# A change to a kernel

A Trainium2 kernel in raw Bass. Each change is traced through the code before it is run; then its result is given, and at the end why.

## The inputs

From the reference program:

~~~python
kernel_name = 'mk_flamingo_gated_d2_seqx_r8_f4d450'
~~~

The reference program's inputs, by name, type and shape:

~~~text
x: float32 [8, 56, 256]
ctx_2048: float32 [8, 1500, 256]
mask_1xSxS2_ff0: float32 [1, 56, 1500]
mask_BxS2_ik0: int32 [8, 1500]
g_xattn: float32 [2]
g_ffn: float32 [2]
L0_xattn_Wq: float32 [256, 2048]
L0_xattn_bq: float32 [2048]
L0_xattn_Wk: float32 [256, 512]
L0_xattn_bk: float32 [512]
L0_xattn_Wv: float32 [256, 512]
L0_xattn_bv: float32 [512]
L0_xattn_Wo: float32 [2048, 256]
L0_xattn_qn_w: float32 [128]
L0_xattn_kn_w: float32 [128]
L0_ffn_w_gate: float32 [1024, 256]
L0_ffn_w_up: float32 [1024, 256]
L0_ffn_w_down: float32 [256, 1024]
L1_xattn_Wq: float32 [256, 256]
L1_xattn_bq: float32 [256]
L1_xattn_Wk: float32 [256, 256]
L1_xattn_bk: float32 [256]
L1_xattn_Wv: float32 [256, 256]
L1_xattn_bv: float32 [256]
L1_xattn_Wo: float32 [256, 256]
L1_xattn_bo: float32 [256]
L1_xattn_ln_gamma: float32 [256]
L1_xattn_ln_beta: float32 [256]
L1_xattn_residual_scale: float32 []
L1_ffn_sw1: float32 [2, 256, 176]
L1_ffn_sb1: float32 [2, 176]
L1_ffn_sw2: float32 [2, 176, 256]
L1_ffn_sb2: float32 [2, 256]
L1_ffn_rw1: float32 [32, 256, 176]
L1_ffn_rb1: float32 [32, 176]
L1_ffn_rw2: float32 [32, 176, 256]
L1_ffn_rb2: float32 [32, 256]
L1_ffn_router_w: float32 [256, 32]
L1_ffn_router_b: float32 [32]
~~~

## The kernel

This version passes the check below. Parts that the changes do not touch are left out, as marked.

~~~python
import math
from contextlib import ExitStack
import concourse.bass as bass
from concourse import mybir
ALU = mybir.AluOpType
ACT = mybir.ActivationFunctionType
AX = mybir.AxisListType
F32 = mybir.dt.float32
F32R = mybir.dt.float32r
BF16 = mybir.dt.bfloat16
I32 = mybir.dt.int32
B, S, H = 8, 56, 256
# ... lines 13 to 17 left out
NT = T // TT
# ... lines 19 to 23 left out
NH, NKV, HD = 16, 4, 128
QG = NH // NKV * S
# ... lines 26 to 42 left out
    def link(self, ins):
        ins.then_inc(self.sem, 1)
        self.n += 1
        self.eng.wait_ge(self.sem, self.base + self.n)
def query_phase(nc, sem, keep, nxt, x_in, wq_in, bq_in, qw_in, kw_in, ident_in, q_scratch):
    with ExitStack() as ctx:
        sb = lambda name, shape, dt=F32: ctx.enter_context(nc.sbuf_tensor(name, shape, dt))
        x, ident, mhalf = keep["x"], keep["ident"], keep["mhalf"]
        wq = sb("wq", [P, KC, NH * HD])
        bq = sb("bq", [TT, NH * HD])
# ... lines 53 to 55 left out
        stats = sb("qa_stats", [TT, NT, 6])
        mv = sb("qa_mv", [TT, NT, 2])
        var = sb("qa_var", [TT, NT])
        rstd = sb("qa_rstd", [TT, NT])
        xn = sb("qa_xn", [TT, NT, H])
        xnT = sb("qa_xnT", [P, KC, T])
        q = sb("qa_q", [TT, NT, NH * HD])
        sq = sb("qa_sq", [TT, 2, 512])
        ssq = sb("qa_ssq", [TT, NT, NH])
        qvar = sb("qa_qvar", [TT, NT, NH])
        qr = sb("qa_qr", [TT, NT, NH])
        qT = sb("qa_qT", [P, 2, 2, NH, S])
# ... lines 68 to 70 left out
        dve_chain, var_ready, rstd_ready, xn_ready, xt_done, xt_copied = (sem(n) for n in (
# ... lines 72 to 93 left out
        def _(pool):
            pool.memset(mhalf[:, :], -0.5).then_inc(mhalf_set, 1)
            pool.wait_ge(mhalf_set, 1)
            pool.wait_ge(var_ready, 1)
            pool.tensor_tensor(rstd[:, :], var[:, :], mhalf[:TT, 0:NT], ALU.pow).then_inc(rstd_ready, 1)
            for t in range(NT):
                pool.wait_ge(qvar_ready, t + 1)
                pool.tensor_tensor(qr[:, t, :], qvar[:, t, :], mhalf[:TT, 0:NH], ALU.pow).then_inc(qr_ready, 1)
# ... lines 102 to 120 left out
        def _(pe):
            pe.wait_ge(loaded_id, 16)
            for t in range(NT):
                pe.wait_ge(xn_ready, t + 1)
                wait_for(pe, xt_copied, t - 1)
                for c in range(KC):
                    mm = pe.transpose(ps[t % 2][:, c * TT:(c + 1) * TT], xn[:, t, c * P:(c + 1) * P],
# ... lines 128 to 153 left out
        def _(dve):
            ch = Chain(dve, dve_chain)
            dve.wait_ge(loaded_x, 16)
            for t in range(NT):
                last = dve.bn_stats(stats[:, t, :], x[:, t, :])
            ch.link(last)
            for t in range(NT):
                last = dve.bn_aggr(mv[:, t, :], stats[:, t, :])
            ch.link(last)
            dve.tensor_scalar(var[:, :], mv[:, :, 1], 1e-5, None, ALU.add).then_inc(var_ready, 1)
            dve.wait_ge(rstd_ready, 1)
            for t in range(NT):
                dve.tensor_scalar(xn[:, t, :], x[:, t, :], mv[:, t, 0:1], rstd[:, t:t + 1],
                                  ALU.subtract, ALU.mult).then_inc(xn_ready, 1)
# ... lines 168 to 205 left out
def attention0_inputs(sem, sb, place, place_w, ctx_in, mask_in, wk_in, bk_in, wv_in, bv_in):
# ... lines 207 to 234 left out
    def split_low(dve):
# ... lines 236 to 238 left out
        for pc in range(2):
            cols = slice(pc * PW, (pc + 1) * PW)
# ... lines 241 to 245 left out
def attention0_phase(nc, sem, keep, pre, load_next, load_weights, ctx_in, q_scratch, o_scratch):
    with ExitStack() as ctx:
# ... lines 248 to 271 left out
        q_raw = sb("b_q", [P, NH * S])
        q_hi = [sb(f"b_q_hi{i}", [P, NH * S], F32R) for i in range(2)]
        q_lo = [sb(f"b_q_lo{i}", [P, NH * S], F32R) for i in range(2)]
        oT = sb("b_oT", [P, NH, 2, S])
# ... lines 276 to 531 left out
        def _(dve):
            def split(b, pc, par):
                dve.wait_ge(ctx_hi, b * PIECES + pc + 1)
                cols = slice(pc * PW, (pc + 1) * PW)
# ... lines 536 to 557 left out
            def keys_low(unit, i):
                b, g, _ = unit
                dve.wait_ge(kt_hi_ready, (b * NKV + g) * QUADS + i + 1)
                cols = slice(i * QW, (i + 1) * QW)
# ... lines 562 to 582 left out
            def outputs(u, g, par, pair):
# ... lines 584 to 586 left out
                dve.tensor_scalar(oT[:, g * NH // NKV:(g + 1) * NH // NKV, par, :],
# ... lines 588 to 639 left out
def layer_norm(dve, ch, x, stats, mv, var, var_ready, rstd_ready, rstd, out, out_ready, base, tiles=range(NT)):
    ts = slice(tiles[0], tiles[-1] + 1)
    for t in tiles:
        last = dve.bn_stats(stats[:, t, :], x[:, t, :])
    ch.link(last)
    for t in tiles:
        last = dve.bn_aggr(mv[:, t, :], stats[:, t, :])
    ch.link(last)
    dve.tensor_scalar(var[:, ts], mv[:, ts, 1], 1e-5, None, ALU.add).then_inc(var_ready, 1)
    dve.wait_ge(rstd_ready, base + 1)
    for t in tiles:
        dve.tensor_scalar(out[:, t, :], x[:, t, :], mv[:, t, 0:1], rstd[:, t:t + 1],
                          ALU.subtract, ALU.mult).then_inc(out_ready, 1)
def ffn0_phase(nc, sem, keep, wo_loaded, o_first_loaded, o_stored, w_loaded, nxt, o_scratch, gates_in, identb_in, had_in, wq1_in, bq1_in):
    with ExitStack() as ctx:
        sb = lambda name, shape, dt=F32: ctx.enter_context(nc.sbuf_tensor(name, shape, dt))
        x, ident, mhalf, gate = keep["x"], keep["ident"], keep["mhalf"], keep["gate"]
        q1T = keep["q1T"]
        oT = [keep["o_first"]] + [sb(f"c_oT{t}", [P, NH, TT]) for t in range(1, NT)]
        wo = keep["wo"]
        w_raw = keep["w_raw"]
        w3 = sb("c_w_ternary", [P, 3, 2048], BF16)
        wabs = sb("c_w_abs", [P, 4])
        wmean = sb("c_w_mean", [P, 4])
        wscale = sb("c_w_scale", [P, 4])
        ones = sb("c_ones", [P, P])
        gate_raw = sb("c_gate_raw", [P, 4])
        identb = sb("c_identb", [P, P], BF16)
        identf = sb("c_had", [P, P])
        stats = sb("c_stats", [TT, NT, 6])
        mv = sb("c_mv", [TT, NT, 2])
        var = sb("c_var", [TT, NT])
        rstd = sb("c_rstd", [TT, NT])
        xn = sb("c_xn", [TT, NT, H])
        amax = sb("c_amax", [TT, 2, NT])
        arec = sb("c_arec", [TT, 2, NT])
        ascale = sb("c_ascale", [TT, 2, NT])
        deq = sb("c_deq", [TT, 3, NT])
        xq = sb("c_xq", [TT, NT, H], BF16)
        xqT = sb("c_xqT", [P, NT, KC, TT], BF16)
        sg = sb("c_silu", [TT, NT, 2, 512])
        inter = sb("c_inter", [TT, NT, F0])
        iT = sb("c_interT", [P, NT, FC0, TT])
        u = [sb(f"c_had{i}", [TT, NT, FC0, P]) for i in range(1)]
        xq_t = u[0][:, :, 0:KC, :].rearrange("p t c d -> p t (c d)")
        zq = sb("c_zq", [TT, NT, F0], BF16)
        zT = sb("c_zT", [P, NT, FC0, TT], BF16)
        xnT = sb("c_xnT", [P, KC, T])
        wq1 = sb("c_wq1", [P, KC, H])
        bq1 = sb("c_bq1", [P, KC])
        ps = [ctx.enter_context(nc.psum_tensor(f"c_ps{i}", [P, 512], F32)) for i in range(8)]
        o_loaded = [o_first_loaded] + [sem(f"c_o_loaded{t}") for t in range(1, NT)]
        (c_loaded, gates_loaded) = (sem(n) for n in (
            "c_others_loaded", "c_gates_loaded"))
        (chain, gate_ready, wabs_ready, wsum_done, w_ready, wo_done) = (sem(n) for n in (
            "c_chain", "c_gate_ready", "c_wabs_ready", "c_wsum_done", "c_w_ready", "c_wo_done"))
        had_summed = sem("c_had_summed")
        (var_ready, rstd_ready, xn_ready, xq_ready, xqt_done, xqt_copied, gu_done, silu_done, inter_ready) = (
            sem(n) for n in ("c_var_ready", "c_rstd_ready", "c_xn_ready", "c_xq_ready", "c_xqT_done", "c_xqT_copied",
                             "c_gate_up_done", "c_silu_done", "c_inter_ready"))
        (it_done, it_copied, had_done, had_copied, zq_ready, zt_done, zt_copied, down_done, xnt_done, xnt_copied,
         q1_done, q1_copied) = (sem(n) for n in (
            "c_interT_done", "c_interT_copied", "c_had_done", "c_had_copied", "c_zq_ready", "c_zT_done",
            "c_zT_copied", "c_down_done", "c_xnT_done", "c_xnT_copied", "c_q1_done", "c_q1_copied"))
        block = ctx.enter_context(nc.Block())
        @block.sync
        def _(sp):
            for t in range(NT):
                if t > 0:
                    sp.wait_ge(o_stored, 16 * (t + 2))
                    sp.dma_start(oT[t][:, :, :], o_scratch[t].rearrange("p (h s) -> p h s", h=NH)).then_inc(o_loaded[t], 16)
                if t == 0:
                    sp.dma_start(gate_raw[:, :], gates_in.partition_broadcast(P)).then_inc(gates_loaded, 16)
            sp.dma_start(identb[:, :], identb_in).then_inc(c_loaded, 16)
            sp.dma_start(identf[:, :], had_in).then_inc(c_loaded, 16)
            sp.dma_start(wq1[:, :, :], wq1_in.rearrange("(c p) n -> p c n", p=P)).then_inc(c_loaded, 16)
            sp.dma_start(bq1[:, :], bq1_in).then_inc(c_loaded, 16)
            sp.wait_ge(wo_done, 1)
            nxt["load"](sp)
        def butterflies(eng, ch, t):
            eng.wait_ge(had_copied, 2 * t + 2)
            a, b = u[0][:, t], inter[:, t, :].rearrange("p (c d) -> p c d", d=P)
            for w in (4, 2, 1):
                av, bv_ = (v.rearrange("p (g two w) d -> p g two (w d)", two=2, w=w) for v in (a, b))
                eng.tensor_tensor(bv_[:, :, 0], av[:, :, 0], av[:, :, 1], ALU.add)
                ch.link(eng.tensor_tensor(bv_[:, :, 1], av[:, :, 0], av[:, :, 1], ALU.subtract))
# ... lines 726 to 734 stand in the diff
        @block.scalar
        def _(act):
            act.wait_ge(gates_loaded, 16)
            act.activation(gate[:, :], gate_raw[:, :], ACT.Tanh).then_inc(gate_ready, 1)
            act.wait_ge(w_loaded, 48)
            for k in range(3):
                act.activation(w3[:, k, :], w_raw[:, k, :], ACT.Abs,
                               accum_out=wabs[:, k:k + 1]).then_inc(wabs_ready, 1)
            def tokens_to_columns(tiles):
                for t in tiles:
# ... lines 745 to 754 stand in the diff
                                   scale=deq[:, 0, t:t + 1]).then_inc(silu_done, 1)
            for t in range(NT):
                for n in range(2):
                    act.wait_ge(it_done, 2 * t + n + 1)
                    act.copy(iT[:, t, 4 * n:4 * n + 4, :],
                             ps[2 * t + n][:, 0:4 * TT].rearrange("p (c s) -> p c s", c=4)).then_inc(it_copied, 1)
            for t in range(NT):
                for n in range(2):
                    act.wait_ge(had_done, 2 * t + n + 1)
                    act.mul(u[0][:, t, 4 * n:4 * n + 4, :].rearrange("p c d -> p (c d)"), ps[2 * t + n][:TT, :],
                            float(F0) ** -0.5).then_inc(had_copied, 1)
            for t in range(NT):
                act.wait_ge(zt_done, t + 1)
                act.copy(zT[:, t, :, :], ps[2 * t].bitcast(BF16)[:, 0:FC0 * TT].rearrange("p (c s) -> p c s", c=FC0)
                         ).then_inc(zt_copied, 1)
            act.wait_ge(wo_done, NT)
            nxt["split_high"](act)
            for t in range(NT):
                act.wait_ge(xnt_done, t + 1)
                act.copy(xnT[:, :, t * TT:(t + 1) * TT], ps[2 * t][:, 0:KC * TT].rearrange("p (c s) -> p c s", c=KC)
                         ).then_inc(xnt_copied, 1)
        @block.tensor
        def _(pe):
            pe.wait_ge(wo_loaded, 16)
# ... lines 779 to 785 stand in the diff
                                   start=h == 0, stop=h == NH - 1)
                mm.then_inc(wo_done, 1)
            pe.wait_ge(c_loaded, 64)
            def tokens_to_columns(tiles):
                for t in tiles:
                    pe.wait_ge(xq_ready, t + 1)
                    for c in range(KC):
# ... lines 793 to 803 stand in the diff
                    else:
                        pe.wait_ge(inter_ready, t + 1)
                    for k in range(2):
                        for c in range(KC):
                            mm = pe.matmul(ps[2 * t + k][:TT, :], xqT[:, t, c, :],
                                           w3[:, k, c * F0 + n * 512:c * F0 + (n + 1) * 512],
                                           start=c == 0, stop=c == KC - 1)
                    mm.then_inc(gu_done, 1)
            for t in range(NT):
                pe.wait_ge(inter_ready, NT + t + 1)
                for n in range(2):
                    for j in range(4):
                        c = 4 * n + j
                        mm = pe.transpose(ps[2 * t + n][:, j * TT:(j + 1) * TT], inter[:, t, c * P:(c + 1) * P],
                                          ident[:TT, :TT])
                    mm.then_inc(it_done, 1)
            for t in range(NT):
                pe.wait_ge(it_copied, 2 * t + 2)
                for n in range(2):
                    for j in range(4):
                        mm = pe.matmul(ps[2 * t + n][:TT, j * P:(j + 1) * P], iT[:, t, 4 * n + j, :], identf[:, :],
                                       start=True, stop=True)
                    mm.then_inc(had_done, 1)
            pe.wait_ge(w_ready, 3)
            for t in range(NT):
                pe.wait_ge(zq_ready, t + 1)
                for c in range(FC0):
                    mm = pe.transpose(ps[2 * t].bitcast(BF16)[:, c * TT:(c + 1) * TT], zq[:, t, c * P:(c + 1) * P],
                                      identb[:TT, :TT])
                mm.then_inc(zt_done, 1)
                pe.wait_ge(zt_copied, t + 1)
                for c in range(FC0):
                    mm = pe.matmul(ps[2 * t + 1][:TT, 0:H], zT[:, t, c, :], w3[:, 2, c * H:(c + 1) * H],
                                   start=c == 0, stop=c == FC0 - 1)
                mm.then_inc(down_done, 1)
            for t in range(NT):
                pe.wait_ge(xn_ready, NT + t + 1)
                for c in range(KC):
                    mm = pe.transpose(ps[2 * t][:, c * TT:(c + 1) * TT], xn[:, t, c * P:(c + 1) * P], ident[:TT, :TT])
                mm.then_inc(xnt_done, 1)
            pe.wait_ge(xnt_copied, NT)
            for o in range(KC):
                for c in range(KC):
                    mm = pe.matmul(ps[2 * o][:, 0:T], wq1[:, c, o * P:(o + 1) * P], xnT[:, c, :],
                                   start=c == 0, stop=c == KC - 1)
                mm.then_inc(q1_done, 1)
        @block.vector
        def _(dve):
            ch = Chain(dve, chain)
            def ternary(k):
                ch.link(dve.tensor_scalar(w_raw[:, k, :], w_raw[:, k, :], wscale[:, k:k + 1], BIG, ALU.mult, ALU.add))
                ch.link(dve.tensor_scalar(w_raw[:, k, :], w_raw[:, k, :], BIG, 1.0, ALU.subtract, ALU.min))
                dve.tensor_scalar(w3[:, k, :], w_raw[:, k, :], -1.0, None, ALU.max).then_inc(w_ready, 1)
            dve.memset(ones[:, :], 1.0).then_inc(wabs_ready, 1)
            dve.wait_ge(gate_ready, 1)
            def scales(n, src, tiles):
                ts = slice(tiles[0], tiles[-1] + 1)
                for t in tiles:
                    last = dve.tensor_reduce(amax[:, n, t:t + 1], src(t), AX.X, ALU.max, apply_absolute_value=True)
                ch.link(last)
                ch.link(dve.tensor_scalar(amax[:, n, ts], amax[:, n, ts], 1e-5, None, ALU.max))
                ch.link(dve.reciprocal(arec[:, n, ts], amax[:, n, ts]))
                ch.link(dve.tensor_scalar(ascale[:, n, ts], arec[:, n, ts], 128.0, None, ALU.mult))
            def residual(t):
                dve.wait_ge(wo_done, t + 1)
                return dve.scalar_tensor_tensor(out=x[:, t, :], in0=ps[2 * t][:TT, 0:H], scalar=gate[:TT, 0:1],
                                                in1=x[:, t, :], op0=ALU.mult, op1=ALU.add)
            def unscale(tiles):
                ts = slice(tiles[0], tiles[-1] + 1)
                for k in range(2):
                    last = dve.tensor_scalar(deq[:, k, ts], amax[:, 0, ts], 1.0 / 128, wmean[:TT, k:k + 1],
                                             ALU.mult, ALU.mult)
                return last
            def quantised(n, tiles):
# ... lines 878 to 905 stand in the diff
                    dve.scalar_tensor_tensor(out=inter[:, t, n * 512:(n + 1) * 512], in0=ps[2 * t + 1][:TT, :],
                                             scalar=deq[:, 1, t:t + 1], in1=sg[:, t, n, :],
                                             op0=ALU.mult, op1=ALU.mult).then_inc(inter_ready, 1)
            ternary(2)
            ch.link(dve.tensor_scalar(wmean[:, 3:4], wmean[:, 2:3], gate[:, 2:3], 1.0 / 128, ALU.mult, ALU.mult))
            for t in range(NT):
                if t < NT - 1:
                    butterflies(dve, ch, t)
                else:
                    dve.wait_ge(had_summed, 3)
                scales(1, lambda t: inter[:, t, :], range(t, t + 1))
                dve.tensor_scalar(deq[:, 2, t:t + 1], amax[:, 1, t:t + 1], wmean[:TT, 3:4], None, ALU.mult)
                ch.link(dve.tensor_scalar(u[0][:, t].rearrange("p c d -> p (c d)"), inter[:, t, :],
                                          ascale[:, 1, t:t + 1], BIG, ALU.mult, ALU.add))
                dve.tensor_scalar(zq[:, t, :], u[0][:, t].rearrange("p c d -> p (c d)"), BIG, 127.0,
                                  ALU.subtract, ALU.min).then_inc(zq_ready, 1)
            for t in range(NT):
                dve.wait_ge(down_done, t + 1)
# ... lines 924 to 930 stand in the diff
                dve.wait_ge(q1_done, o + 1)
                dve.tensor_scalar(q1T[:, o, :], ps[2 * o][:, 0:T], bq1[:, o:o + 1], None, ALU.add).then_inc(q1_copied, 1)
            dve.wait_ge(q1_copied, KC)
PC1, CP1 = 3, 4
W1 = CP1 * CH
def attention1_inputs(sem, sb, place, ctx_in, mask_in, wk_in, bk_in, wv_in, bv_in, eye8_in, eye4_in):
    t = {"wkv": sb("d_wkv", [P, 2, KC, H]), "raw": place("d_ctx", NH * H, [2, KC, W1]), "w_loaded": sem("d_w_loaded"),
         "whi": sb("d_whi", [P, 2, KC, H], F32R), "wlo": sb("d_wlo", [P, 2, KC, H], F32R),
         "chi": place("d_ctx_hi", 0, [2, KC, W1], F32R), "clo": place("d_ctx_lo", 2 * KC * W1, [2, KC, W1], F32R),
         "bk": sb("d_bk", [P, KC]), "bv": sb("d_bv", [GW, NG1]), "eye8": sb("d_eye8", [P, 8]),
         "eye4": sb("d_eye4", [GW, HPG]), "mask_i": sb("d_mask_i", [CH, B, NC], I32), "m_loaded": sem("d_misc_loaded"),
         "w_hi": sem("d_w_hi"), "ctx_hi": sem("d_ctx_hi"), "ctx_lo": sem("d_ctx_lo"),
         "ctx_loaded": [sem(f"d_ctx_loaded{i}") for i in range(2)]}
    def load(sp):
        for k, w in enumerate((wk_in, wv_in)):
            sp.dma_start(t["wkv"][:, k], w.rearrange("(c p) n -> p c n", p=P)).then_inc(t["w_loaded"], 16)
        for pc in range(2):
            sp.dma_start(t["raw"][:, pc], ctx_in[0, :, pc * W1:(pc + 1) * W1].rearrange("(c p) s -> p c s", p=P)
                         ).then_inc(t["ctx_loaded"][pc], 16)
        for name, src in (("bk", bk_in), ("bv", bv_in), ("eye8", eye8_in), ("eye4", eye4_in)):
            sp.dma_start(t[name][:, :], src).then_inc(t["m_loaded"], 16)
        sp.dma_start(t["mask_i"][:, :, :], mask_in).then_inc(t["m_loaded"], 16)
    def split_high(act):
        act.wait_ge(t["w_loaded"], 32)
        act.copy(t["whi"][:, :, :, :], t["wkv"][:, :, :, :]).then_inc(t["w_hi"], 1)
        for pc in range(2):
            act.wait_ge(t["ctx_loaded"][pc], 16)
            act.copy(t["chi"][:, pc], t["raw"][:, pc]).then_inc(t["ctx_hi"], 1)
    def split_low(dve):
        dve.wait_ge(t["w_hi"], 1)
        dve.tensor_tensor(t["wlo"][:, :, :, :], t["wkv"][:, :, :, :], t["whi"].bitcast(F32)[:, :, :, :], ALU.subtract)
        for pc in range(2):
            dve.wait_ge(t["ctx_hi"], pc + 1)
            dve.tensor_tensor(t["clo"][:, pc], t["raw"][:, pc], t["chi"][:, pc].bitcast(F32), ALU.subtract
                              ).then_inc(t["ctx_lo"], 1)
    t["load"], t["split_high"], t["split_low"] = load, split_high, split_low
    return t
def attention1_phase(nc, sem, keep, place_w, pre, load_next, ctx_in):
    with ExitStack() as ctx:
        sb = lambda name, shape, dt=F32: ctx.enter_context(nc.sbuf_tensor(name, shape, dt))
        q1T, o1T = keep["q1T"], keep["o1T"]
        HW = 8 * S
        VW = GW + 2
        STEPS = 2 * NC
        HALF_AT = (0, 4, 8, 12, 16, 20)
        RECIPS = ((0, 2), (2, 4), (4, 6), (6, 7), (7, 8))
        AHEAD = 3
        whi, wlo, raw, chi, clo, ctx_loaded, w_hi, ctx_hi, ctx_lo = (
            pre[n] for n in ("whi", "wlo", "raw", "chi", "clo", "ctx_loaded", "w_hi", "ctx_hi", "ctx_lo"))
        bk, bv, eye8, eye4, mask_i, m_loaded = (pre[n] for n in ("bk", "bv", "eye8", "eye4", "mask_i", "m_loaded"))
        att = place_w("d_attend", 2 * KC * S2, [B, NC])[:CH]
        e_scale = sb("d_exp_scale", [CH, B, NC])
        e_bias = sb("d_exp_bias", [CH, B, NC])
        esc = sb("d_exp_scale_now", [CH, 2, NC])
        ebi = sb("d_exp_bias_now", [CH, 2, NC])
        k_hi = [place_w("d_kT_hi0", 0, [KC, S2], F32R), sb("d_kT_hi1", [P, KC, S2], F32R)]
        k_lo = [place_w("d_kT_lo0", KC * S2, [KC, S2], F32R), sb("d_kT_lo1", [P, KC, S2], F32R)]
        v_hi = [sb(f"d_v_hi{i}", [CH, NC, NG1, VW], F32R) for i in range(2)]
        v_lo = [sb(f"d_v_lo{i}", [CH, NC, NG1, VW], F32R) for i in range(2)]
        q1_hi = sb("d_q1_hi", [P, KC, T], F32R)
        q1_lo = q1T
        q_hi = [sb(f"d_q_hi{i}", [P, 2, 8, S], F32R) for i in range(2)]
        q_lo = [sb(f"d_q_lo{i}", [P, 2, 8, S], F32R) for i in range(2)]
        p = [sb(f"d_p{i}", [CH, HW]) for i in range(3)]
        p_hi = [sb(f"d_p_hi{i}", [CH, HW], F32R) for i in range(3)]
        p_lo = [sb(f"d_p_lo{i}", [CH, HW], F32R) for i in range(3)]
        ones = sb("d_ones", [P, GW])
        consts = sb("d_one_zero", [CH, 2, NC * NG1])
        den = sb("d_den", [P, NG1, HPG * S])
        o_m = sb("d_o_masked", [GW, NG1, HPG, S])
        d_m = sb("d_den_masked", [GW, NG1, HPG, S])
        dsum = sb("d_sums", [GW, NG1, T])
        bank = lambda name: ctx.enter_context(nc.psum_tensor(name, [P, 512], F32))
        ps_s = [bank(f"d_ps_s{i}") for i in range(4)]
        ps_r = [ps_s[2], ps_s[3]]
        ps_k, ps_v = bank("d_ps_k"), bank("d_ps_v")
        ps_o = [bank(f"d_ps_o{i}") for i in range(2)]
        prep, now_ready, q_ready, chain = (sem(n) for n in (
            "d_prepared", "d_now_ready", "d_q_ready", "d_chain"))
        (k_done, khi_ready, k_split, v_done, vhi_ready, v_split, s_done, exp_done, p_clipped, phi_ready,
# ... lines 1011 to 1043 left out
        def _(pool):
# ... lines 1045 to 1060 left out
            def finish(ch, n):
                b0, b1 = RECIPS[n]
                cols = slice(b0 * S, b1 * S)
# ... lines 1064 to 1215 left out
        def _(dve):
# ... lines 1217 to 1220 left out
            def half_out(b, par, h):
                pc, half = h // 2, h % 2
                dve.wait_ge(khi_ready, 6 * b + h + 1)
                cols = slice(pc * W1, (pc + 1) * W1)
# ... lines 1225 to 1254 left out
            def recip(n):
                cols = slice(RECIPS[n][0] * S, RECIPS[n][1] * S)
# ... lines 1257 to 1319 left out
def experts_phase(nc, sem, keep, pre, rw_in, rb_in, w1_in, b1_in, w2_in, b2_in, out):
# ... lines 1321 to 1326 left out
    with ExitStack() as ctx:
# ... lines 1328 to 1338 left out
        stats = sb("e_stats", [TT, NT, 6])
        mv = sb("e_mv", [TT, NT, 2])
        var = sb("e_var", [TT, NT])
        rstd = sb("e_rstd", [TT, NT])
        xn = sb("e_xn", [TT, NT, H])
# ... lines 1344 to 1372 left out
        (r_loaded, sent_set, var_ready, rstd_ready, xn_ready, wo_done, chain,
         xnt_done, xnt_copied, lg_done, max_ready, exp_done, gates_ready, gates_used, gt_copied,
         x_ready, stored) = (sem("e_" + n) for n in (
            "router_loaded", "sentinels_set", "var_ready", "rstd_ready",
            "xn_ready", "wo_done", "chain", "xnT_done", "xnT_copied", "logits_done", "max_ready", "exp_done",
# ... lines 1378 to 1407 left out
        def _(pool):
# ... lines 1409 to 1411 left out
            for n in range(2):
                pool.wait_ge(var_ready, n + 1)
                pool.tensor_tensor(rstd[:, :], var[:, :], mhalf[:TT, 0:NT], ALU.pow).then_inc(rstd_ready, 1)
# ... lines 1415 to 1462 left out
        def _(pe):
# ... lines 1464 to 1469 left out
            for t in range(NT):
                pe.wait_ge(xn_ready, t + 1)
                for c in range(KC):
                    mm = pe.transpose(ps[t][:, c * TT:(c + 1) * TT], xn[:, t, c * P:(c + 1) * P], ident[:TT, :TT])
# ... lines 1474 to 1524 left out
        def _(dve):
# ... lines 1526 to 1543 left out
            for t in range(NT):
# ... lines 1545 to 1554 left out
                last = dve.bn_stats(stats[:, t, :], dt)
            ch.link(last)
            for t in range(NT):
                last = dve.bn_aggr(mv[:, t, :], stats[:, t, :])
            ch.link(last)
            dve.tensor_scalar(var[:, :], mv[:, :, 1], 1e-5, None, ALU.add).then_inc(var_ready, 1)
            for t in range(NT):
                last = dve.scalar_tensor_tensor(out=dn[:, t, :], in0=d[:, t, :], scalar=mv[:, t, 0:1], in1=gamma[:, :],
                                                op0=ALU.subtract, op1=ALU.mult)
            ch.link(last)
            dve.wait_ge(rstd_ready, 1)
            for t in range(NT):
                last = dve.scalar_tensor_tensor(out=dn[:, t, :], in0=dn[:, t, :], scalar=rstd[:, t:t + 1], in1=beta[:, :],
# ... lines 1568 to 1571 left out
            layer_norm(dve, ch, x, stats, mv, var, var_ready, rstd_ready, rstd, xn, xn_ready, 1)
# ... lines 1573 to 1635 left out
def flamingo_program(nc, a, out):
    with ExitStack() as ctx:
# ... lines 1638 to 1649 left out
        place = shared_area(nc, sb, "area", max(2 * KC * S2, NH * H + 2 * KC * W1))
        place_w = shared_area(nc, sb, "area_w", max(3 * KC * NKV * 2 * HD, 3 * KC * F0, 2 * KC * S2 + B * NC))
        keep["w_raw"] = place_w("w_raw", 0, [3, KC * F0])
        keep["wo"] = place("wo", 0, [NH, H])
        keep["o_first"] = place("o_first", NH * H, [NH, TT])
        q_scratch = nc.dram_tensor("q_scratch", [B, P, NH, S], F32).ap()
        o_scratch = nc.dram_tensor("o_scratch", [NT, P, NH * TT], F32).ap()
        with ExitStack() as ctx0:
# ... lines 1658 to 1663 left out
            def load_output_product(sp):
# ... lines 1665 to 1667 left out
                sp.dma_start(keep["o_first"][:, :, :], o_scratch[0].rearrange("p (h s) -> p h s", h=NH)
# ... lines 1669 to 1738 left out
~~~

## The check

Each version is built for the chip and then run in the instruction-level simulator with its race detector on. The run must end, and the outputs must be finite and agree with the reference within bounds. A version can fail by a data race, a semaphore race, a deadlock, NaN or inf, wrong values, a read of memory that it has not written, or a refusal by the build. The simulator fills memory that was never written with NaN and refuses most reads of bytes that still belong to an earlier tile.

## Change 1, to the kernel above

~~~diff
--- before.py
+++ after.py
@@ -726,9 +726,9 @@
                 a, b = b, a
         @block.gpsimd
         def _(pool):
-            for n in range(3):
+            for n in range(4):
                 pool.wait_ge(var_ready, n + 1)
-                ts = (slice(0, NT // 2), slice(NT // 2, NT), slice(0, NT))[n]
+                ts = (slice(0, 2), slice(2, 3), slice(3, NT), slice(0, NT))[n]
                 pool.tensor_tensor(rstd[:, ts], var[:, ts], mhalf[:TT, ts], ALU.pow).then_inc(rstd_ready, 1)
                 if n == 1:
                     butterflies(pool, Chain(pool, had_summed), NT - 1)
@@ -745,10 +745,10 @@
                     act.wait_ge(xqt_done, t + 1)
                     act.copy(xqT[:, t, :, :], ps[2 * t].bitcast(BF16)[:, 0:KC * TT].rearrange("p (c s) -> p c s", c=KC)
                              ).then_inc(xqt_copied, 1)
-            tokens_to_columns(range(NT // 2))
+            tokens_to_columns(range(NT - 1))
             for n in range(2):
                 for t in range(NT):
-                    if n == 0 and t == NT // 2:
+                    if n == 0 and t == NT - 1:
                         tokens_to_columns(range(t, NT))
                     act.wait_ge(gu_done, n * NT + t + 1)
                     act.activation(sg[:, t, n, :], ps[2 * t][:TT, :], ACT.Silu,
@@ -779,7 +779,7 @@
             for t in range(NT):
                 pe.wait_ge(o_loaded[t], 16)
                 for h in range(NH):
-                    if t == NT - 2 and h == 3 * NH // 4:
+                    if t == 1 and h == 0:
                         pe.wait_ge(wabs_ready, 4)
                         pe.matmul(ps[7][:, 0:3], ones[:, :], wabs[:, 0:3], start=True, stop=True).then_inc(wsum_done, 1)
                     mm = pe.matmul(ps[2 * t][:TT, 0:H], oT[t][:, h, :], wo[:, h, :],
@@ -793,11 +793,11 @@
                         mm = pe.transpose(ps[2 * t].bitcast(BF16)[:, c * TT:(c + 1) * TT], xq[:, t, c * P:(c + 1) * P],
                                           identb[:TT, :TT])
                     mm.then_inc(xqt_done, 1)
-            tokens_to_columns(range(NT // 2))
+            tokens_to_columns(range(NT - 1))
             pe.wait_ge(w_ready, 2)
             for n in range(2):
                 for t in range(NT):
-                    if n == 0 and t == NT // 2:
+                    if n == 0 and t == NT - 1:
                         tokens_to_columns(range(t, NT))
                     if n == 0:
                         pe.wait_ge(xqt_copied, t + 1)
@@ -878,28 +878,24 @@
                 layer_norm(dve, ch, x, stats, mv, var, var_ready, rstd_ready, rstd, xn, xn_ready, n, tiles)
                 dve.wait_ge(xn_ready, tiles[-1] + 1)
                 scales(0, lambda t: xn[:, t, :], tiles)
-                if n == 1:
-                    ch.link(unscale(tiles))
+                ch.link(unscale(tiles))
                 for t in tiles:
                     last = dve.tensor_scalar(xq_t[:, t, :], xn[:, t, :], ascale[:, 0, t:t + 1], BIG, ALU.mult, ALU.add)
                 ch.link(last)
                 for t in tiles:
                     dve.tensor_scalar(xq[:, t, :], xq_t[:, t, :], BIG, 127.0, ALU.subtract, ALU.min).then_inc(xq_ready, 1)
-            halves = range(0, NT // 2), range(NT // 2, NT)
-            for t in halves[0]:
-                last = residual(t)
-            ch.link(last)
-            quantised(0, halves[0])
+            residual(0)
             dve.wait_ge(wsum_done, 1)
             ch.link(dve.tensor_scalar(wmean[:, 0:3], ps[7][:, 0:3], 1.0 / (F0 * H), 1e-5, ALU.mult, ALU.max))
             ch.link(dve.reciprocal(wscale[:, 0:3], wmean[:, 0:3]))
-            ch.link(unscale(halves[0]))
             ternary(0)
             ternary(1)
-            for t in halves[1]:
-                last = residual(t)
-            ch.link(last)
-            quantised(1, halves[1])
+            ch.link(residual(1))
+            quantised(0, range(2))
+            ch.link(residual(2))
+            quantised(1, range(2, 3))
+            ch.link(residual(3))
+            quantised(2, range(3, NT))
             for n in range(2):
                 for t in range(NT):
                     dve.wait_ge(silu_done, n * NT + t + 1)
@@ -924,7 +920,7 @@
                 last = dve.scalar_tensor_tensor(out=x[:, t, :], in0=ps[2 * t + 1][:TT, 0:H], scalar=deq[:, 2, t:t + 1],
                                                 in1=x[:, t, :], op0=ALU.mult, op1=ALU.add)
             ch.link(last)
-            layer_norm(dve, ch, x, stats, mv, var, var_ready, rstd_ready, rstd, xn, xn_ready, 2)
+            layer_norm(dve, ch, x, stats, mv, var, var_ready, rstd_ready, rstd, xn, xn_ready, 3)
             dve.wait_ge(c_loaded, 64)
             nxt["split_low"](dve)
             for o in range(KC):
~~~

### Trace

1. Hunks in order.
 - Pool: the loop goes from 3 trips to 4, with slices 0:2, 2:3, 3:NT, 0:NT over `rstd`, `var`, `mhalf`; semaphores `var_ready`, `rstd_ready`. The line `if n == 1:` and its `butterflies` call are context and unchanged.
 - Act: `tokens_to_columns` covers NT - 1 tiles first, and the last tile is taken inside the n == 0 loop (`xqt_done`, `xqt_copied`, `xqT`).
 - PE, output product: the `ps[7]` column-sum matmul moves to t == 1, h == 0 (`wabs_ready`, `wsum_done`).
 - PE, tokens: the same re-split as on Act (`xq_ready`, `xqt_done`).
 - DVE: `unscale` now runs in every `quantised`; the order becomes residual(0), weight scales, ternaries, residual(1), and groups of tiles {0,1}, {2}, {3}.
 - DVE: the last `layer_norm` takes base 3 instead of 2.

2. Sizes. T is B*S = 448. `oT[t]` holds TT tokens for each t, the PSUM names run `ps[2 * t]` and `ps[2 * t + 1]` over 8 banks, and the slices end at index 3, so NT = 4 and TT = 112. The old `NT // 2` halves were {0,1} and {2,3}; the new groups are {0,1}, {2}, {3}. `tokens_to_columns(range(NT - 1))` is tiles 0, 1, 2.

3. Moved `ps[7]` matmul. Can its wait be met at t == 1? `wabs_ready` receives three increments from the Act `Abs` loop and one from `dve.memset(ones...)`, 4 in all. Act needs only `gates_loaded` and `w_loaded` 48 for these, and DVE issues the memset first. Neither depends on PE. The wait is met.
 Is bank 7 free? Its next writer is the gate/up matmul for t = 3, k = 1, which stands behind `xq_ready` 4. DVE reads `ps[7]` after `wsum_done`, earlier in its program than the fourth `xq_ready`. The matmul comes before tile 1's accumulation into `ps[2]`, a different bank, so its start flag clears no bits of that group. This closes.

4. DVE beginning. `residual(0)` waits `wo_done` 1, reads `ps[0]`, writes `x[:, 0]`, and has no link. Does `quantised(0, range(2))` read `x[:, 0]` too early? The Trainium skill warns that the pipeline flush does not make a same-engine read safe, but that a semaphore or an intervening operation does; between them stand several linked operations (`wmean`, `wscale`, the ternaries) and `ch.link(residual(1))`. ScalarE and VectorE queues are strict FIFO, and the chain waits on later instructions of that queue. This closes.
 `ternary(0)` overwrites `w3[:, 0, :]`, which Act's `Abs` wrote: the path is `wabs_ready` 4, the PE matmul, `wsum_done`, DVE. The final Act increment covers all three k. PE reads `w3` for k = 0, 1 only after `w_ready` 2. This closes.

5. `unscale` in group 0 reads `wmean[:TT, 0:2]`. It is written and linked before `ternary(0)`, and `amax[:, 0, ts]` is linked inside `scales`. `deq[:, 0, t]` is therefore written before the `xq_ready` of that group, which precedes Act's Silu read through `xqt_done`, `xqt_copied` and `gu_done`. This closes.

6. Counts for the groups. `layer_norm` adds one `var_ready` per call and waits `rstd_ready` base + 1:
 - `quantised(0, range(2))`: `var_ready` 1, waits `rstd_ready` 1, `xn_ready` 2.
 - `quantised(1, range(2, 3))`: `var_ready` 2, waits `rstd_ready` 2, `xn_ready` 3.
 - `quantised(2, range(3, NT))`: `var_ready` 3, waits `rstd_ready` 3, `xn_ready` 4.
 - final: `var_ready` 4, waits `rstd_ready` 4, `xn_ready` 8.
 The PE's late `xn_ready, NT + t + 1` runs 5 to 8. As numbers, the bases agree with four Pool trips.

7. Pool, run by hand.
 - n = 0: waits `var_ready` 1, pow on columns 0:2, `rstd_ready` = 1.
 - n = 1: waits `var_ready` 2, pow on column 2:3, `rstd_ready` = 2. Then `if n == 1` holds, and `butterflies(pool, Chain(pool, had_summed), NT - 1)` begins with `eng.wait_ge(had_copied, 2 * t + 2)`, t = 3, so `had_copied` must reach 8.
 - n = 2, the pow for column 3, stands after that wait in the same instruction stream.
 In the old code the trip n = 1 was the last one before gate/up, so butterflies followed all the token statistics. Now tile 3's pow is behind it. Can `had_copied` reach 8 without `rstd_ready` 3?

8. Follow `had_copied`. Its only printed increments are the eight `act.mul(u[0]...)`, two per tile, after Act's gate/up loop. In that loop at n == 0, t == 3 Act calls `tokens_to_columns(range(3, 4))`, which waits `xqt_done` 4. PE increments it the fourth time only after `pe.wait_ge(xq_ready, t + 1)` with t = 3, which is 4. `xq_ready` 4 comes from the last line of `quantised(2, range(3, NT))` on DVE. That call's `layer_norm` waits `dve.wait_ge(rstd_ready, base + 1)` = 3. `rstd_ready` 3 is Pool's n = 2 trip. The ring is Pool on `had_copied` 8, Act on `xqt_done` 4, PE on `xq_ready` 4, DVE on `rstd_ready` 3, back to Pool.
 Could another engine supply one of these? `rstd_ready` is created in this phase as `c_rstd_ready`, and Pool is its only incrementer in the printed body. `had_copied` has only Act. The ring has no exit.

9. State when it stops: Act has done tiles 0 to 2 of `xqT` and the Silu for n = 0 on tiles 0, 1, 2; PE has issued their gate/up; DVE has written `var[:, 3]` and sits at `rstd_ready` 3 with the value 2; `had_copied` is 0.

10. Does anything go wrong before that point? Transposes into `ps[0]`, `ps[2]`, `ps[4]` wait `xq_ready` 1, 2, 3, each after the residual read of that bank. Gate/up for tile t waits `xqt_copied` t + 1, after Act's read of `ps[2t]`. DVE's residual(3) reads `ps[6]` after `wo_done` 4, while PE works in lower banks. Pool's pow touches only columns whose `var` was just announced. `xq_t` aliases `u[0]`, whose other writers (`act.mul`) are never reached. No race is found ahead of the stop.

11. Weighing. The four-way wait ring is met on every schedule, because each wait stands in its engine's program order ahead of the increment the next engine needs. The rest of the change (moved column sums, split groups, bases) closes. The forecast is a deadlock, with Pool in the butterflies after trip n = 1 while tile 3's reciprocal root is still to come.

Verdict before the run: it deadlocks (chance of passing: 2 in 100).

### Result

The version deadlocked.

~~~text
DeadlockException: Deadlock detected!
simulate(): machine quiescent with 70 timeline(s) still parked — deadlock:
  core 0 I-6532: parked on SemWait { wait: SyncWait { sync_type: semaphore, id: 188, ant_name: Some("c_had_copied"), wait_mode: sem_ge_imm, wait_value: Some(8), wait_reg: None }, receive_overhead_ns: 35 }
  core 0 I-6566: parked on SemWait { wait: SyncWait { sync_type: semaphore, id: 180, ant_name: Some("c_xqT_done"), wait_mode: sem_ge_imm, wait_value: Some(4), wait_reg: None }, receive_overhead_ns: 8 }
[cut]
~~~

## Trying a fix

Steps 7 and 8 found this ring. I-6532, parked on `c_had_copied` for 8, fits Pool's `butterflies` wait under `if n == 1:`; I-6566, on `c_xqT_done` for 4, fits Act's column copy of tile 3. The message is cut after these two. `butterflies` has to follow trip n = 2.

~~~diff
--- before.py
+++ after.py
@@ -731,5 +731,5 @@
                 ts = (slice(0, 2), slice(2, 3), slice(3, NT), slice(0, NT))[n]
                 pool.tensor_tensor(rstd[:, ts], var[:, ts], mhalf[:TT, ts], ALU.pow).then_inc(rstd_ready, 1)
-                if n == 1:
+                if n == 2:
                     butterflies(pool, Chain(pool, had_summed), NT - 1)
         @block.scalar
~~~

Pool now issues the power for tile 3 before it waits for `had_copied` 8, so `rstd_ready` reaches 3 and the ring opens. Trip n = 3 still follows `butterflies`, and its `var_ready` 4 comes after DVE's `had_summed` 3, as before the change. The counts agree. The remaining risk is a race in the reordered groups past the old stop, chiefly over `xq_t` and `u[0]` or the banks; every such pair traced is ordered by waits. Chance of passing: 88 in 100.

The patched version passed the check.

The run confirms that moving `butterflies` to trip n = 2 lets the program end without a race and with values in bounds; the patched version was not run on a chip. The patch cures the fault: tile 3's power now stands ahead of the `had_copied` wait. It keeps the groups {0,1}, {2}, {3} and the moved `ps[7]` matmul.

## Why change 1 failed

The deciding rule comes from the code: each engine's stream meets its waits in order, so an increment placed behind a wait cannot help to satisfy that wait. Before the change, trip n = 1 covered `slice(NT // 2, NT)`, the last token statistics that the gate/up products need, and that protected the `if`. A chip would hang too (not run); the Trainium skill's page on debugging hangs names unsatisfiable semaphore waits as a usual cause.

The trace in hindsight. The forecast of a deadlock was right, and by the real cause: steps 7 and 8 decide the case and hold. Step 10 is incomplete where it names only `act.mul` as the other writers of `u[0]`: the butterflies (after `a, b = b, a`) and the `tensor_scalar` on DVE ahead of `zq` write it too, but they stand behind `had_copied` and are not reached either.

The message shows the Pool and Act waits directly; the PE and DVE waits of step 8 are not in the printed part and follow from the code. In the patched version only the `if` differs from the failing one, so its pass shows that the simulator accepts the moved `ps[7]` matmul, the early `unscale` and the new bases, as steps 3 to 6 found. Step 2 inferred NT = 4 and TT = 112 from the slices and the eight banks; the printed 8 and 4 agree with NT = 4.

To carry over. When a loop that serves one group per trip is re-cut into more trips, recheck every `if n == k` inside it: a wait hung on one trip must still come after every trip whose increment that wait depends on.
